# A change to a kernel

A Trainium2 kernel in raw Bass for eight cores. Each change is traced through the code before it is run; then its result is given, and at the end why.

## The inputs

From the reference program:

~~~python
kernel_name = 'mk_prb_d1_jaxref_1024_09bb2d'
def setup_inputs(seed: int = 0):
    np.random.seed(seed)
    _w = jnp.asarray
    def _L0_attn_setup():
        import jax, jax.numpy as jnp
        from jax import lax
        import numpy as np
        import math
        EMBED_DIM = 1024
        NUM_HEADS = 16
        REDUCTION = 2
        key = jax.random.key(seed)
        ks = jax.random.split(key, 11)
        B, N, C = (2, 4096, EMBED_DIM)
        s = 1.0 / math.sqrt(C)
        return {'x': jax.random.normal(ks[0], (B, N, C), jnp.float32), 'q_w': jax.random.normal(ks[1], (C, C), jnp.float32) * s, 'q_b': jax.random.normal(ks[2], (C,), jnp.float32) * s, 'k_w': jax.random.normal(ks[3], (C, C), jnp.float32) * s, 'k_b': jax.random.normal(ks[4], (C,), jnp.float32) * s, 'v_w': jax.random.normal(ks[5], (C, C), jnp.float32) * s, 'v_b': jax.random.normal(ks[6], (C,), jnp.float32) * s, 'conv_w': jax.random.normal(ks[7], (C, 1, 3), jnp.float32) * 0.5, 'conv_b': jax.random.normal(ks[8], (C,), jnp.float32) * 0.1, 'out_w': jax.random.normal(ks[9], (C, C), jnp.float32) * s, 'out_b': jax.random.normal(ks[10], (C,), jnp.float32) * s}
    _L0_attn_in = _L0_attn_setup()
    def _L0_ffn_setup():
        import jax, jax.numpy as jnp
        import numpy as np
        H = 1024
        I = 4096
        E = 4
        LN_EPS = 1e-12
        def _layer_norm(x, gamma, beta, eps=LN_EPS):
            mu = jnp.mean(x, axis=-1, keepdims=True)
            var = jnp.mean(jnp.square(x - mu), axis=-1, keepdims=True)
            return (x - mu) * jax.lax.rsqrt(var + eps) * gamma + beta
        key = jax.random.key(seed)
        ks = jax.random.split(key, 8)
        B, S = (4, 512)
        scale = 0.02
        return {'hidden_states': jax.random.normal(ks[0], (B, S, H), jnp.float32), 'W_router': jax.random.normal(ks[1], (H, E), jnp.float32) * scale, 'W1': jax.random.normal(ks[2], (E, H, I), jnp.float32) * scale, 'b1': jax.random.normal(ks[3], (E, I), jnp.float32) * scale, 'Wo': jax.random.normal(ks[4], (I, H), jnp.float32) * scale, 'bo': jax.random.normal(ks[5], (H,), jnp.float32) * scale, 'ln_gamma': jnp.ones((H,), jnp.float32), 'ln_beta': jnp.zeros((H,), jnp.float32)}
    _L0_ffn_in = _L0_ffn_setup()
    _d = {
        "L0_attn_x": _L0_attn_in["x"],
        "L0_attn_q_w": _L0_attn_in["q_w"],
        "L0_attn_q_b": _L0_attn_in["q_b"],
        "L0_attn_k_w": _L0_attn_in["k_w"],
        "L0_attn_k_b": _L0_attn_in["k_b"],
        "L0_attn_v_w": _L0_attn_in["v_w"],
        "L0_attn_v_b": _L0_attn_in["v_b"],
        "L0_attn_conv_w": _L0_attn_in["conv_w"],
        "L0_attn_conv_b": _L0_attn_in["conv_b"],
        "L0_attn_out_w": _L0_attn_in["out_w"],
        "L0_attn_out_b": _L0_attn_in["out_b"],
        "L0_ffn_W_router": _L0_ffn_in["W_router"],
        "L0_ffn_W1": _L0_ffn_in["W1"],
        "L0_ffn_b1": _L0_ffn_in["b1"],
        "L0_ffn_Wo": _L0_ffn_in["Wo"],
        "L0_ffn_bo": _L0_ffn_in["bo"],
        "L0_ffn_ln_gamma": _L0_ffn_in["ln_gamma"],
        "L0_ffn_ln_beta": _L0_ffn_in["ln_beta"],
    }
    _x0 = _d["L0_attn_x"]
    _d["L0_attn_x"] = jax.random.normal(jax.random.fold_in(jax.random.key(seed), 1), (16, 2048, 1024), dtype=_x0.dtype)
    del _x0
    return _d
~~~

## The kernel

This version passes the check below. Parts that the changes do not touch are left out, as marked.

~~~python
import numpy as np
import contextlib
import concourse.bass as bass
import concourse.mybir as mybir
from concourse.bass_utils import run_bass_kernel_spmd
F32 = mybir.dt.float32
BF16 = mybir.dt.bfloat16
I32 = mybir.dt.int32
U8 = mybir.dt.uint8
AF = mybir.ActivationFunctionType
ALU = mybir.AluOpType
AX = mybir.AxisListType
N_CORES = 8
D = 1024
CC = 8
NE = 4
NIS = 8
# ... lines 18 to 27 left out
class Emitter:
    def __init__(self):
        self.ops = {e: [] for e in ENGS}
    def emit(self, eng, fn, waits=(), incs=()):
        ws = tuple((s, v) for (s, v) in waits if v and v > 0)
# ... lines 33 to 35 left out
    def run(self, eng_name, eng):
        for fn, waits, incs in self.ops[eng_name]:
            for s, v in waits:
# ... lines 39 to 70 left out
        np.asarray(inputs["L0_attn_v_b"], np.float32),
    ], axis=0))
    d["eye"] = np.eye(128, dtype=np.float32)
    d["tri"] = f(np.triu(np.ones((128, 128), np.float32), 1))
    return d
# ... lines 76 to 81 stand in the diff
    NKC = KEYS // 128
    NQB = seq // 512
    NTOK = nb * seq
    TILE = 256
    NJ = (NTOK + NE * (TILE - 1)) // TILE
    NSL = NJ * (TILE // 128)
    NW1SLOT = 6
    NPAIR = NQB * HP
    nc = bass.Bass("TRN2", target_bir_lowering=False)
    def din(name, shape, dt=F32):
        return nc.dram_tensor(name, shape, dt, kind="ExternalInput").ap()
    def dint(name, shape, dt):
        return nc.dram_tensor(name, shape, dt, kind="Internal").ap()
    x_d = din("x", [NTOK, D])
    out_d = nc.dram_tensor("out", [NTOK, D], F32, kind="ExternalOutput").ap()
    qwT_d, kwT_d, vwT_d, owT_d = [din(n, [128, CC * D]) for n in ("qwT", "kwT", "vwT", "owT")]
# ... lines 98 to 101 left out
    b1_d = din("b1", [NE * 128, 32])
    wo_d = din("wo", [NIS, 128, 4 * D])
    rows_d = din("rows", [5, D])
    tri_d, eye_d = din("tri", [128, 128]), din("eye", [128, 128])
    scrW1 = dint("scrW1", [NE * NIS * 128, CC * 512], BF16)
# ... lines 107 to 120 stand in the diff
    sXNB = [mksem(f"sXNB{i}") for i in range(2)]
    sSTL = [mksem(f"sSTL{i}") for i in range(3)]
    sSTS = [mksem(f"sSTS{i}") for i in range(3)]
    sW1 = [mksem(f"sW1_{i}") for i in range(6)]
    sWo = [mksem(f"sWo{i}") for i in range(NIS)]
    sB1 = [mksem(f"sB1_{i}") for i in range(2)]
    sXB = [mksem(f"sXB{i}") for i in range(3)]
    sXG = [mksem(f"sXG{i}") for i in range(2)]
    sXA = [mksem(f"sXA{i}") for i in range(2)]
    sYO = [mksem(f"sYO{i}") for i in range(2)]
    sT, sSC, sV, sG = mksem("sT"), mksem("sSC"), mksem("sV"), mksem("sG")
    own = {"tensor": sT, "scalar": sSC, "vector": sV, "gpsimd": sG}
    E = Emitter()
    K = Tok()
    def op(eng, fn, waits=(), inc=True):
        E.emit(eng, fn, waits=list(waits), incs=[(own[eng], 1)] if inc else [])
        return (own[eng], own[eng].n)
    def dma(eng, fn, sem, waits=()):
        E.emit(eng, fn, waits=list(waits), incs=[(sem, 16)])
        return (sem, sem.n)
# ... lines 141 to 147 left out
    perm = sb("perm", [128, NSL], I32)
# ... lines 149 to 159 left out
    def place(name, shape, dt, off):
        with contextlib.ExitStack() as c:
            if off:
                c.enter_context(nc.sbuf_tensor("pad_" + name, [128, off], U8))
            return c.enter_context(nc.sbuf_tensor(name, shape, dt))
    def bank(name, shape, dt, at):
        with contextlib.ExitStack() as c:
            if at:
                c.enter_context(nc.psum_tensor("pad_" + name, [128, at * 512], F32))
            return c.enter_context(nc.psum_tensor(name, shape, dt))
    KB = 1024
    O_QT, O_KT, O_V, O_OW, O_QW, O_VW, O_KW, O_ROWS = [k * KB for k in (0, 32, 48, 64, 80, 96, 112, 128)]
    O_XNT = 144 * KB
# ... lines 173 to 176 left out
    O_STG = O_RC + 2 * KB
# ... lines 178 to 180 left out
    ow = place("ow", [128, CC * D], BF16, O_OW)
    qw = place("qw", [128, CC * D], BF16, O_QW)
    vw = place("vw", [128, CC * D], BF16, O_VW)
    kw = place("kw", [128, CC * D], BF16, O_KW)
    wrb = place("wrb", [128, NE, D], F32, O_KW)
    row = [place(f"row{i}", [128, D], F32, O_ROWS + i * 4 * KB) for i in range(4)]
    xnT = [place(f"xnT{i}", [128, CC, 520], BF16, O_XNT + i * 8320) for i in range(2)]
# ... lines 188 to 193 left out
    otp = [place(f"otp{i}", [128, HP, 512], BF16, O_OTP + i * 8 * KB) for i in range(2)]
    rc = place("rc", [128, 512], F32, O_RC)
    stg = [place(f"stg{i}", [128, D], F32, O_STG + i * 4 * KB) for i in range(3)]
    ps_s = [bank(f"ps_s{i}", [128, 1024], F32, 2 * i) for i in range(2)]
    ps_q = [bank(f"ps_q{i}", [128, 512], F32, i) for i in range(4)]
    ps_a = [bank(f"ps_a{i}", [128, 512], F32, 4 + 2 * i) for i in range(2)]
    ps_m = [bank(f"ps_m{i}", [128, 512], F32, 5 + 2 * i) for i in range(2)]
    ps_t = {i: bank(f"ps_t{i}", [128, CC, 128], BF16, i) for i in (5, 7)}
    m_const = None
    for dst, src in [(eye_bf, eye_d), (qb_sb, qb_d), (kb_sb, kb_d), (convw_sb, convw_d), (convb_sb, convb_d)]:
        m_const = dma("gpsimd", lambda g, d_=dst, s_=src: g.dma_start(d_[:, :], s_[:, :]), sCONST)
    op("vector", lambda v: v.memset(mhalf[:, :], -0.5))
# ... lines 206 to 213 stand in the diff
    q_last, kv_last, conv_last = {}, {}, {}
    def a_load(gt):
        s_ = ring["n"] % 4
        ring["n"] += 1
        m = dma("sync", lambda s, s_=s_: s.dma_start(row[s_][:, :], x_d[gt * 128:(gt + 1) * 128, :]),
                sX[s_], ring["free"][s_])
        tile_in[gt] = [s_, m]
    def a_stats(gt):
        s_, m = tile_in[gt]
        for h in range(2):
            m2 = op("vector", lambda v, h_=h: v.bn_stats(
                lst[:, s_, 6 * h_:6 * h_ + 6], row[s_][:, h_ * 512:(h_ + 1) * 512]), [m])
        m = op("vector", lambda v: v.bn_aggr(lmv[:, s_, :], lst[:, s_, :]), [m2])
        m = op("vector", lambda v: v.tensor_scalar(
            lrs[:, s_, 0:1], lmv[:, s_, 1:2], LN1_EPS, None, op0=ALU.add), [m])
        m = op("gpsimd", lambda g: g.tensor_tensor(
            lrs[:, s_, 1:2], lrs[:, s_, 0:1], mhalf[:, 0:1], op=ALU.pow), [m])
        tile_in[gt].append(m)
    def a_norm(gt):
        s_, _, m = tile_in[gt]
        x2 = gt % 2
        m = op("vector", lambda v: v.tensor_scalar(
            lrs[:, s_, 2:3], lmv[:, s_, 0:1], lrs[:, s_, 1:2], -1.0, op0=ALU.mult, op1=ALU.mult), [m])
        m1 = op("scalar", lambda s: s.activation(
            row[s_][:, :], row[s_][:, :], AF.Identity, bias=lrs[:, s_, 2:3], scale=lrs[:, s_, 1:2]), [m])
        xn_at[gt] = dma("sync", lambda s: s.dma_start(xn_d[gt * 128:(gt + 1) * 128, :], row[s_][:, :]),
                        sXN[s_], [m1])
        m2 = op("scalar", lambda s: s.copy(xnb[x2][:, :], row[s_][:, :]), [m1] + ring["xnb"][x2])
        xnb_at[gt] = dma("sync", lambda s: s.dma_start(xnb_d[gt * 128:(gt + 1) * 128, :], xnb[x2][:, :]),
                         sXNB[x2], [m2])
        ring["free"][s_] = [xn_at[gt], m2]
        tile_in[gt].append(m2)
    def a_transpose(gt, at):
        b, t = divmod(gt, NT)
        blk, q = t // 4, t % 4
        x2, dst = gt % 2, xnT[(t // 4) % 2]
        gb = b * NQB + blk
        m2 = tile_in[gt][3]
        for cc in range(CC):
            m = op("tensor", lambda t_, c=cc: t_.transpose(
                ps_t[at][:, c, :], xnb[x2][:, c * 128:(c + 1) * 128], eye_bf[:, :]),
                ([m2, m_const] + K.bank[at]) if cc == 0 else [], inc=cc == CC - 1)
        ring["xnb"][x2] = [m, xnb_at[gt]]
        w = [m]
        if gb >= 2:
            w.append(q_last[gb - 2])
        me = op("vector", lambda v: v.tensor_copy(dst[:, :, 8 + q * 128:8 + (q + 1) * 128], ps_t[at][:, :, :]), w)
        K.bank[at] = [me]
        if q == 0 and blk == 0:
            op("vector", lambda v: v.memset(dst[:, :, 7:8], 0.0), w)
        if q == 3:
            xnt_at[gb] = me
            if blk < NQB - 1:
                w = [me]
                if gb >= 1:
                    w.append(q_last[gb - 1])
                op("vector", lambda v: v.tensor_copy(
                    xnT[(blk + 1) % 2][:, :, 7:8], dst[:, :, 519:520]), w)
    qev, kev, vev = {}, {}, {}
    s_last, pv_last = {}, {}
    qr = [0]
    def acc_bank():
        r = qr[0] % 4
        qr[0] += 1
        return r
    xd_free = [[], []]
    conv_m = {}
    def conv(b, blk, cc):
        x = xnT[blk % 2]
        i = cc % 2
        gb = b * NQB + blk
        w = [xnt_at[gb], m_const]
        if cc == 0:
            w = w + xd_free[blk % 2] + ([pv_last[b - 1]] if b else [])
        m = op("vector", lambda v: v.tensor_scalar(
            ctmp[2 * i][:, :], x[:, cc, 7:518:2], convw_sb[:, 3 * cc:3 * cc + 1], convb_sb[:, cc:cc + 1],
            op0=ALU.mult, op1=ALU.add), w)
        m = op("vector", lambda v: v.scalar_tensor_tensor(
            ctmp[2 * i + 1][:, :], x[:, cc, 8:519:2], convw_sb[:, 3 * cc + 1:3 * cc + 2], ctmp[2 * i][:, :],
            op0=ALU.mult, op1=ALU.add), [m])
        conv_m[gb] = op("vector", lambda v: v.scalar_tensor_tensor(
            xd[blk % 2][:, cc, :], x[:, cc, 9:520:2], convw_sb[:, 3 * cc + 2:3 * cc + 3], ctmp[2 * i + 1][:, :],
            op0=ALU.mult, op1=ALU.add), [m])
    def q_group(b, blk, oc):
        gb = b * NQB + blk
        r = acc_bank()
        for cc in range(CC):
            m = op("tensor", lambda t, c=cc: t.matmul(
                ps_q[r][:, :], qw[:, c * D + oc * 128:c * D + (oc + 1) * 128], xnT[blk % 2][:, c, 8:520],
                start=(c == 0), stop=(c == CC - 1)),
                ([W["q"], xnt_at[gb]] + K.bank[r]) if cc == 0 else [], inc=cc == CC - 1)
        q_last[gb] = m
        w = [m, m_const] + ([s_last[(b - 1, blk)]] if b else [])
        qev[(b, blk)] = op("scalar", lambda s: s.activation(
            qT[:, blk, oc, :], ps_q[r][:, :], AF.Identity, bias=qb_sb[:, oc:oc + 1]), w)
        K.bank[r] = [qev[(b, blk)]]
    def k_group(b, blk, oc):
        gb = b * NQB + blk
        r = acc_bank()
        for cc in range(CC):
            m = op("tensor", lambda t, c=cc: t.matmul(
                ps_q[r][:, 0:256], kw[:, c * D + oc * 128:c * D + (oc + 1) * 128], xd[blk % 2][:, c, :],
                start=(c == 0), stop=(c == CC - 1)),
                ([W["k"], conv_m[gb]] + K.bank[r]) if cc == 0 else [], inc=cc == CC - 1)
        kv_last["k", gb] = m
        w = [m, m_const] + ([s_last[(b - 1, NQB - 1)]] if b else [])
        kev[(b, blk)] = op("scalar", lambda s: s.activation(
            kT[:, oc, blk * 256:(blk + 1) * 256], ps_q[r][:, 0:256], AF.Identity, bias=kb_sb[:, oc:oc + 1]), w)
        K.bank[r] = [kev[(b, blk)]]
    def v_group(b, blk, kt, oh):
        gb = b * NQB + blk
        r = acc_bank()
        for cc in range(CC):
            m = op("tensor", lambda t, c=cc: t.matmul(
                ps_q[r][:, :], xd[blk % 2][:, c, kt * 128:(kt + 1) * 128],
                vw[:, c * D + oh * 512:c * D + (oh + 1) * 512], start=(c == 0), stop=(c == CC - 1)),
                ([W["v"], conv_m[gb]] + K.bank[r]) if cc == 0 else [], inc=cc == CC - 1)
        kv_last["v", gb] = m
        xd_free[blk % 2] = [m]
        w = [m, W["vb"]] + ([pv_last[b - 1]] if b else [])
        vev[(b, blk)] = op("vector", lambda v: v.tensor_tensor(
# ... lines 335 to 376 stand in the diff
                    accum_out=lg[:, t_ * NE + e_:t_ * NE + e_ + 1]), [m, W["wr"], q_last[(b + 1) * NQB - 1], (sV, sV.n)])
                ring["free"][s_] = [me]
                yield True
        K.router = me
        for e in range(NE):
            dst = masks_all[:, b * NT * NE + e:(b + 1) * NT * NE:NE]
            first = True
            for j in range(NE):
# ... lines 385 to 387 left out
                to = dst if first else mtmp[:, :]
# ... lines 389 to 394 left out
        K.masks = m
    cast = {"n": 0}
    stn = [0]
    stg_free = [[], [], []]
    out_x = {}
    otp_at, op_last = {}, {}
    def load_out_x(gt):
        s_ = stn[0] % 3
        stn[0] += 1
        out_x[gt] = (s_, dma("sync", lambda s: s.dma_start(stg[s_][:, :], x_d[gt * 128:(gt + 1) * 128, :]),
                             sSTL[s_], stg_free[s_]))
    def out_unit(b, qb, u, si):
        tt, oh = divmod(u, 2)
        gt = b * NT + qb * 4 + tt
        for oc in range(CC):
            m = op("tensor", lambda t, o=oc: t.matmul(
                ps_a[si][:, :], otp[qb % 2][:, o, tt * 128:(tt + 1) * 128],
                ow[:, o * D + oh * 512:o * D + (oh + 1) * 512], start=(o == 0), stop=(o == CC - 1)),
                ([otp_at[(b, qb)], W["o"]] + K.bank[4 + 2 * si]) if oc == 0 else [], inc=oc == CC - 1)
        op_last[(b, qb)] = m
        s_, mx = out_x[gt]
        m = op("vector", lambda v: v.tensor_tensor(
            stg[s_][:, oh * 512:(oh + 1) * 512], ps_a[si][:, :], stg[s_][:, oh * 512:(oh + 1) * 512], op=ALU.add),
# ... lines 418 to 432 stand in the diff
            w = [e_at[g - 2]] if g >= 2 else K.bank[2 * (g % 2)] + K.bank[2 * (g % 2) + 1]
            if hp == 0 and kc == 0:
                w = w + [qev[(b, qb)]]
            if g < NKC:
                w = w + [kev[(b, kc // 2)]]
            for h in range(2):
                m = op("tensor", lambda t, h_=h: t.matmul(
                    ps_s[g % 2][:, h_ * 512:(h_ + 1) * 512],
                    kT[64 * h_:64 * (h_ + 1), hp, kc * 128:(kc + 1) * 128],
                    qT[64 * h_:64 * (h_ + 1), qb, hp, :], start=True, stop=True), w if h == 0 else [], inc=h == 1)
# ... lines 443 to 452 left out
        def values(g):
            P, kc = divmod(g, NKC)
# ... lines 455 to 466 left out
            for h in range(2):
                m = op("tensor", lambda t, h_=h: t.matmul(
                    ps_m[si][64 * h_:64 * (h_ + 1), :], ones64[:, :],
                    pbuf[g % 4][:, h_ * 512:(h_ + 1) * 512], start=(kc == 0), stop=(kc == NKC - 1)),
                    inc=h == 1)
# ... lines 472 to 489 left out
        for g in range(NG):
            P, kc = divmod(g, NKC)
            qb, hp = divmod(P, HP)
            if kc == 0 and cast["n"] < NE * NIS and (P % 4 < 3 if b == 0 else P % 2 == 0):
                cast["n"] += 1
                dma("gpsimd", lambda g_, p_=cast["n"] - 1: g_.dma_start(
                    scrW1[p_ * 128:(p_ + 1) * 128, :], w1_d[p_, :, :]), sCAST, [(sT, sT.n)])
            expo(g)
            if g + 2 < NG:
# ... lines 499 to 510 stand in the diff
        at = [O_XNT]
        def rsb(name, shape, dt=F32):
            t = place("rt_" + name, shape, dt, at[0])
            at[0] += (shape[1] * 4 + 31) // 32 * 32
            return t
        tri = rsb("tri", [128, 128])
        onesf = rsb("ones", [128, 128])
        pre = rsb("pre", [128, NM])
        cum = [rsb(f"cum{i}", [128, NM]) for i in range(2)]
        tot = rsb("tot", [128, NM])
        cnt = rsb("cnt", [128, 4 * NE])
# ... lines 522 to 547 stand in the diff
        op("tensor", lambda t: t.matmul(pp[:, 0, :], tri[:, :], masks_all[:, :], start=True, stop=True),
           [m_tri, K.masks, m_fill] + K.bank[a], inc=False)
        m_pt = op("tensor", lambda t: t.matmul(pp[:, 1, :], onesf[:, :], masks_all[:, :], start=True, stop=True))
        dve(lambda v: v.tensor_copy(pre[:, :], pp[:, 0, :]), [m_pt])
        K.bank[a] = [dve(lambda v: v.tensor_copy(tot[:, :], pp[:, 1, :]))]
        dve(lambda v: v.tensor_copy(cum[0][:, :], tot[:, :]))
        yield "sum"
        cur, sh = 0, 1
        while sh < NTT:
# ... lines 557 to 563 left out
        inc = cum[cur]
# ... lines 565 to 583 left out
        K.texp = dve(lambda v: v.tensor_copy(texp[:, :], jf[:, NJ:2 * NJ]))
        yield "texp"
        dve(lambda v: v.tensor_scalar(cnt[:, 3 * NE:4 * NE], cnt[:, 2 * NE:3 * NE], float(TILE), None, op0=ALU.mult))
        dve(lambda v: v.tensor_tensor(pre[:, :], pre[:, :], inc[:, :], op=ALU.add))
        dve(lambda v: v.tensor_tensor(pre[:, :], pre[:, :], tot[:, :], op=ALU.subtract))
        for e in range(NE):
            dve(lambda v, e_=e: v.tensor_scalar(
                pre[:, e_:NM:NE], pre[:, e_:NM:NE], cnt[:, 3 * NE + e_:3 * NE + e_ + 1], None, op0=ALU.add))
        dve(lambda v: v.tensor_tensor(pre[:, :], pre[:, :], masks_all[:, :], op=ALU.mult))
        dve(lambda v: v.tensor_reduce(posf[:, 0:NTT], pre.rearrange("p (t e) -> p t e", e=NE), axis=AX.X, op=ALU.add))
        yield "slot"
        dve(lambda v: v.tensor_copy(posi[:, 0:NTT], posf[:, 0:NTT]))
        dve(lambda v: v.tensor_scalar(posi[:, NTT:2 * NTT], posi[:, 0:NTT], 7, None, op0=ALU.arith_shift_right))
# ... lines 597 to 611 stand in the diff
    xb = place("ff_xb", [128, 3, 2, D], BF16, O_ROWS)
    xg = place("ff_xg", [128, 2, CC, TILE], BF16, O_XNT)
    it = place("ff_it", [128, 3, 4, TILE], BF16, O_XNT + 8 * KB)
    yb = place("ff_yb", [128, 2, 2, D], F32, O_OW)
    xr = place("ff_xr", [128, 2, 2, D], F32, O_OTP)
    xa = place("ff_xa", [128, 2, D], F32, O_P)
    gam, bet, bo = [place("ff_" + n, [128, D], F32, O_STG + i * 4 * KB) for i, n in enumerate(("gam", "bet", "bo"))]
    pu = [bank(f"ff_pu{i}", [128, 2, TILE], F32, i) for i in range(3)]
    ptr = bank("ff_pt", [128, CC, 128], BF16, 3)
    py = bank("ff_py", [128, 4, 512], F32, 4)
    def row_bc(i):
        return rows_d[i:i + 1, :].broadcast_to([128, D])
    M = {}
    def ffn_rows():
        free = [t for f in stg_free for t in f]
        for dst, i in ((gam, 0), (bet, 1), (bo, 3)):
# ... lines 628 to 630 left out
    u_done, d_done, t_done = {}, {}, {}
    tev, gel, yev, xr_free, xa_free, rs = {}, {}, {}, {}, {}, {}
# ... lines 633 to 636 left out
    def by_expert(s, table, base, rows, step):
# ... lines 638 to 640 left out
        at = s.snap(q, donate=True, min_val=base, max_val=(NE - 1) * step + base)
        view = table[0:rows, :]
        return q, bass.AP(tensor=view.tensor, offset=at, ap=view.ap)
    def dyn_load(s, dst, table, base, step):
        q, src = by_expert(s, table, base, 128, step)
# ... lines 646 to 652 left out
    def load_w1(k):
        j, i = divmod(k, NIS)
        sl = k % NW1SLOT
        if i == 0:
            E.emit("sync", lambda s, j_=j: read_expert(s, j_), waits=[K.texp] if j == 0 else [])
            E.emit("sync", lambda s, j_=j: dyn_load(
                s, b1t[:, j_ % 2, :].bitcast(U8), b1_d.bitcast(U8), 0, 128 * 128),
                waits=[gel[(j - 2, NIS - 1, 1)]] if j >= 2 else [], incs=[(sB1[j % 2], 16)])
            b1_ld[j] = (sB1[j % 2], sB1[j % 2].n)
        E.emit("sync", lambda s, i_=i, sl_=sl: dyn_load(
            s, w1[:, sl_, :].bitcast(U8), scrW1.bitcast(U8), i_ * 128 * CC * 1024, NIS * 128 * CC * 1024),
            waits=[u_done[divmod(k - NW1SLOT, NIS)]] if k >= NW1SLOT else [
                (sCAST, sCAST.n), (q_last[nb * NQB - 1], kv_last["v", nb * NQB - 1], K.router)[k // 2]],
            incs=[(sW1[sl], 16)])
        w1_ld[k] = (sW1[sl], sW1[sl].n)
    def gather_x(j):
        for a in range(2):
            E.emit("gpsimd", lambda g, j_=j, a_=a: g.indirect_dma_start(
                xr[:, j_ % 2, a_, :], None, xn_d[:, :],
                bass.IndirectOffsetOnAxis(perm[:, 2 * j_ + a_:2 * j_ + a_ + 1], 0)),
                waits=[xr_free[(j - 2, a)]] if j >= 2 else [op_last[(nb - 1, NQB - 1)]], incs=[(sXG[j % 2], 16)])
        xr_ld[j] = (sXG[j % 2], sXG[j % 2].n)
    def gather_a(j, a):
        w = [xa_free[(j - 1, a)]] if j >= 1 else [M["bet"]] + [(q, q.n) for q in sSTS]
        E.emit("gpsimd", lambda g, j_=j, a_=a: g.indirect_dma_start(
            xa[:, a_, :], None, xa_d[:, :],
            bass.IndirectOffsetOnAxis(perm[:, 2 * j_ + a_:2 * j_ + a_ + 1], 0)),
            waits=w, incs=[(sXA[a], 16)])
        xa_ld[(j, a)] = (sXA[a], sXA[a].n)
    def gather_b(j):
        for a in range(2):
# ... lines 684 to 690 stand in the diff
        w = w + K.bank[3]
        for cc in range(CC):
            E.emit("tensor", lambda t, j_=j, a_=a, c=cc: t.transpose(
                ptr[:, c, :], xb[:, j_ % 3, a_, c * 128:(c + 1) * 128], eye_bf[:, :]),
                waits=w if cc == 0 else [], incs=[(sT, 1)] if cc == CC - 1 else [])
        t_done[(j, a)] = (sT, sT.n)
        w = [t_done[(j, a)]]
        if j >= 2:
            w.append(u_done[(j - 2, NIS - 1)])
        E.emit("vector", lambda v, j_=j, a_=a: v.tensor_copy(
            xg[:, j_ % 2, :, a_ * 128:(a_ + 1) * 128], ptr[:, :, :]), waits=w, incs=[(sV, 1)])
        tev[(j, a)] = (sV, sV.n)
        K.bank[3] = [tev[(j, a)]]
    def up(j, i):
        k = j * NIS + i
        for h in range(2):
# ... lines 707 to 710 left out
            for q in range(2):
                ic = 2 * h + q
                for cc in range(CC):
                    E.emit("tensor", lambda t, r_=r, q_=q, ic_=ic, c=cc, j_=j, sl=k % NW1SLOT: t.matmul(
                        pu[r_][:, q_, :], w1[:, sl, c * 512 + ic_ * 128:c * 512 + (ic_ + 1) * 128],
                        xg[:, j_ % 2, c, :], start=(c == 0), stop=(c == CC - 1)),
                        waits=w if (q == 0 and cc == 0) else [],
                        incs=[(sT, 1)] if (q == 1 and cc == CC - 1) else [])
            m = (sT, sT.n)
            u_done[(j, i)] = m
            for q in range(2):
# ... lines 722 to 727 left out
                E.emit("scalar", lambda s, r_=r, q_=q, ic_=ic, i_=i, j_=j, k_=k: s.activation(
                    it[:, k_ % 3, ic_, :], pu[r_][:, q_, :], AF.Gelu,
                    bias=b1t[:, j_ % 2, i_ * 4 + ic_:i_ * 4 + ic_ + 1]),
                    waits=w, incs=[(sSC, 1)] if q == 1 else [])
# ... lines 732 to 735 left out
    def down(j, i):
        k = j * NIS + i
        for a in range(2):
            for oh in range(2):
                for ic in range(4):
                    w = []
                    if a == 0 and oh == 0 and ic == 0:
                        w = [gel[(j, i, 1)]]
                        if j == 0:
                            w.append(wo_ld[i])
                    if i == 0 and ic == 0:
                        w = w + ([yev[(j - 1, a, oh)]] if j else K.bank[4 + 2 * a + oh])
                    E.emit("tensor", lambda t, a_=a, o=oh, ic_=ic, i_=i, k_=k: t.matmul(
                        py[:, 2 * a_ + o, :], it[:, k_ % 3, ic_, a_ * 128:(a_ + 1) * 128],
                        wo[:, i_, ic_ * D + o * 512:ic_ * D + (o + 1) * 512],
                        start=(i_ == 0 and ic_ == 0), stop=(i_ == NIS - 1 and ic_ == 3)),
                        waits=w, incs=[(sT, 1)] if (a == 1 and oh == 1 and ic == 3) else [])
        d_done[(j, i)] = (sT, sT.n)
    def finish(j):
        p = j % 2
        def v1(fn, waits=()):
            E.emit("vector", fn, waits=waits, incs=[(sV, 1)])
# ... lines 758 to 766 left out
        for a in range(2):
# ... lines 768 to 776 left out
            E.emit("gpsimd", lambda g, a_=a: g.tensor_tensor(
                rsd[:, 2 + a_:3 + a_], rsd[:, a_:a_ + 1], mhalf[:, a_:a_ + 1], op=ALU.pow),
                waits=[m], incs=[(sG, 1)])
            rs[a] = (sG, sG.n)
        for a in range(2):
# ... lines 782 to 788 left out
            E.emit("gpsimd", lambda g, y_=y, j_=j, a_=a: g.indirect_dma_start(
                out_d[:, :], bass.IndirectOffsetOnAxis(perm[:, 2 * j_ + a_:2 * j_ + a_ + 1], 0), y_, None,
                bounds_check=NTOK - 1, oob_is_err=False), waits=[m], incs=[(sYO[p], 16)])
# ... lines 792 to 797 left out
    def load_wo(i):
        w = s_last[(nb - 1, 2 if i < 3 else 3)] if i < 6 else pv_last[nb - 1]
        wo_ld[i] = dma("gpsimd", lambda g: g.dma_start(wo[:, i, :], wo_d[i, :, :]), sWo[i], [w])
    def ffn(tail):
        for a in range(2):
            transpose_x(0, a)
# ... lines 804 to 813 stand in the diff
                        gather_b(3)
                        for j_ in range(2):
                            gather_x(j_)
                            gather_a(0, j_)
# ... lines 818 to 824 stand in the diff
                if i == 6 and j + 4 < NJ:
# ... lines 826 to 841 stand in the diff
        if P >= NPAIR - 4:
            gt = NT + P - (NPAIR - 4)
            if kc == 1:
                a_stats(gt)
            elif kc == 4:
# ... lines 847 to 863 stand in the diff
                M["rt"] = True
                for j in range(3):
                    gather_b(j)
                for i in range(3):
                    if P >= 3 * HP:
                        load_wo(i)
        elif "rt" in M and "w1" not in M and P >= 3 * HP:
            M["w1"] = True
# ... lines 872 to 878 left out
    E.emit("sync", None, waits=[(sYO[0], sYO[0].n), (sYO[1], sYO[1].n)])
# ... lines 880 to 905 left out
~~~

## The check

Each version is built for the chip and then run in the instruction-level simulator with its race detector on. The run must end, and the outputs must be finite and agree with the reference within bounds. A version can fail by a data race, a semaphore race, a deadlock, NaN or inf, wrong values, a read of memory that it has not written, or a refusal by the build. The simulator fills memory that was never written with NaN and refuses most reads of bytes that still belong to an earlier tile.

## Change 1, to the kernel above

~~~diff
--- before.py
+++ after.py
@@ -76,6 +76,7 @@
 class Tok:
     def __init__(self):
         self.bank = {i: [] for i in range(8)}
+        self.store = []
 def build_nc(seq=2048, nb=2, debug=False):
     NT = seq // 128
     KEYS = seq // 2
@@ -107,14 +108,12 @@
     xn_d = dint("xn_d", [NTOK + 128, D], F32)
     xnb_d = dint("xnb_d", [NTOK + 128, D], BF16)
     xa_d = dint("xa_d", [NTOK + 128, D], F32)
-    perm_d = dint("perm_d", [NSL * 128, 1], I32)
     st = contextlib.ExitStack()
     def sb(name, shape, dt):
         return st.enter_context(nc.sbuf_tensor(name, shape, dt))
     def mksem(name):
         return Sem(st.enter_context(nc.semaphore(name)), name)
-    sCONST, sCAST, sROW, sPERM = [mksem(n) for n in ("sCONST", "sCAST", "sROW", "sPERM")]
-    sRT, sRT2, sRT3 = [mksem(n) for n in ("sRT", "sRT2", "sRT3")]
+    sCONST, sCAST, sROW, sRT, sRT2 = [mksem(n) for n in ("sCONST", "sCAST", "sROW", "sRT", "sRT2")]
     sWQ, sWK, sWV, sWO, sWR, sVB = [mksem(n) for n in ("sWQ", "sWK", "sWV", "sWO", "sWR", "sVB")]
     sX = [mksem(f"sX{i}") for i in range(4)]
     sXN = [mksem(f"sXN{i}") for i in range(4)]
@@ -206,8 +205,7 @@
     m_ones = op("vector", lambda v: v.memset(ones64[:, :], 1.0))
     def load_w(dst, src, sem, waits=()):
         return dma("gpsimd", lambda g: g.dma_start(dst[:, :], src[:, :]), sem, waits)
-    W = {"q": load_w(qw, qwT_d, sWQ), "k": load_w(kw, kwT_d, sWK),
-         "v": load_w(vw, vwT_d, sWV), "o": load_w(ow, owT_d, sWO)}
+    W = {}
     ring = {"n": 0, "free": [[], [], [], []], "xnb": [[], []]}
     tile_in = {}
     xn_at, xnb_at, xnt_at = {}, {}, {}
@@ -335,42 +333,37 @@
             v_sb[:, 2 * blk + kt, oh * 512:(oh + 1) * 512], ps_q[r][:, :],
             vb_bc[:, oh * 512:(oh + 1) * 512], op=ALU.add), w)
         K.bank[r] = [vev[(b, blk)]]
-    def project(b, tail):
+    def project(b, order, todo):
         W["vb"] = dma("sync", lambda s: s.dma_start(vb_bc[:, :], rows_d[4:5, :].broadcast_to([128, D])), sVB,
                       [pv_last[b - 1]] if b else [])
-        for blk in range(NQB):
-            nxt = [b * NT + 4 * (blk + 1) + t for t in range(4)] if blk + 1 < NQB else []
-            todo = {}
-            def at(g, fn):
-                todo.setdefault(g, []).append(fn)
-            for c in range(CC):
-                at(c, lambda c_=c: conv(b, blk, c_))
-            for t, gt in enumerate(nxt):
-                at((0, 1, 2, 3)[t], lambda g_=gt: a_load(g_))
-                at((2, 6, 9, 11)[t], lambda g_=gt: a_stats(g_))
-                at((6, 9, 13, 15)[t], lambda g_=gt: a_norm(g_))
-                at((8, 12, 16, 18)[t], lambda g_=gt, t_=t: a_transpose(g_, (5, 7)[t_ % 2]))
-            if blk == 0:
-                for u, fn in enumerate(tail):
-                    at(1 + u, fn)
-            groups = [lambda o=oc: q_group(b, blk, o) for oc in range(CC)]
-            groups += [lambda o=oc: k_group(b, blk, o) for oc in range(CC)]
-            groups += [lambda k=kt, o=oh: v_group(b, blk, k, o) for kt in range(2) for oh in range(2)]
-            for g, grp in enumerate(groups):
-                for fn in todo.get(g, []):
+        for kind, blk in order:
+            for i in range(4 if kind == "v" else 8):
+                for fn in todo.get((kind, blk, i), []):
                     fn()
-                grp()
+                if kind == "q":
+                    q_group(b, blk, i)
+                elif kind == "k":
+                    k_group(b, blk, i)
+                else:
+                    v_group(b, blk, i // 2, i % 2)
         for e in range(NE):
             W["wr"] = dma("sync", lambda s, e_=e: s.dma_start(
                 wrb[:, e_, :], wr_d[e_:e_ + 1, :].broadcast_to([128, D])), sWR,
                 [kv_last["k", b * NQB + NQB - 1]])
     def router(b):
-        for t in range(NT):
-            gt = b * NT + t
+        got = {}
+        def fetch(t):
             s_ = ring["n"] % 4
             ring["n"] += 1
-            m = dma("sync", lambda s, s_=s_, g_=gt: s.dma_start(row[s_][:, :], xn_d[g_ * 128:(g_ + 1) * 128, :]),
-                    sX[s_], ring["free"][s_] + [xn_at[gt]])
+            gt = b * NT + t
+            got[t] = (s_, dma("sync", lambda s: s.dma_start(row[s_][:, :], xn_d[gt * 128:(gt + 1) * 128, :]),
+                              sX[s_], ring["free"][s_] + [xn_at[gt]]))
+        for t in range(3):
+            fetch(t)
+        for t in range(NT):
+            if t + 3 < NT:
+                fetch(t + 3)
+            s_, m = got[t]
             for e in range(NE):
                 me = op("vector", lambda v, s_=s_, e_=e, t_=t: v.scalar_tensor_tensor(
                     dump[:, :], row[s_][:, :], 1.0, wrb[:, e_, :], op0=ALU.mult, op1=ALU.mult,
@@ -418,15 +411,19 @@
             [m, mx])
         K.bank[4 + 2 * si] = [m]
         if oh == 1:
-            st_ = dma("sync", lambda s: s.dma_start(xa_d[gt * 128:(gt + 1) * 128, :], stg[s_][:, :]), sSTS[s_], [m])
-            stg_free[s_] = [st_]
-            if gt + 2 < (b + 1) * NT:
-                load_out_x(gt + 2)
+            K.store.append((b, gt, s_, m))
+    def flush_stores():
+        for b, gt, s_, m in K.store:
+            stg_free[s_] = [dma("sync", lambda s, g_=gt, s_=s_: s.dma_start(
+                xa_d[g_ * 128:(g_ + 1) * 128, :], stg[s_][:, :]), sSTS[s_], [m])]
+            if gt + 3 < (b + 1) * NT:
+                load_out_x(gt + 3)
+        K.store = []
     def attention(b, side):
         NG = NPAIR * NKC
         s_at, e_at, pv_at = {}, {}, {}
-        load_out_x(b * NT)
-        load_out_x(b * NT + 1)
+        for t in range(3):
+            load_out_x(b * NT + t)
         def scores(g):
             P, kc = divmod(g, NKC)
             qb, hp = divmod(P, HP)
@@ -499,12 +496,18 @@
                 scores(g + 2)
             if kc == 5 and qb >= 1:
                 out_unit(b, qb - 1, hp, (P + 1) % 2)
+            if kc == 1:
+                flush_stores()
             side(P, kc)
             values(g)
         for i in range(4):
             K.bank[i] = [e_at[NG - 1]]
     def out_tail(b):
-        return [lambda u_=u: out_unit(b, NQB - 1, u_, u_ % 2) for u in range(2 * 4)]
+        def unit(u):
+            out_unit(b, NQB - 1, u, u % 2)
+            if u % 2 == 0 or u == 7:
+                flush_stores()
+        return [lambda u_=u: unit(u_) for u in range(2 * 4)]
     def route():
         NTT = nb * NT
         NM = NTT * NE
@@ -522,26 +525,31 @@
         cnti = rsb("cnti", [128, NE], I32)
         posf = rsb("posf", [128, 4 * NTT])
         posi = rsb("posi", [128, 2 * NTT], I32)
-        tok = rsb("tok", [128, NTT], I32)
-        fill = rsb("fill", [128, NSL], I32)
+        ioti = rsb("ioti", [128, 128], I32)
+        iota = rsb("iota", [128, 128])
+        tokc = rsb("tokc", [128, 2])
+        slot = rsb("slot", [128, 3 * NSL])
         jio = rsb("jio", [1, NJ], I32)
         jf = rsb("jf", [1, 3 * NJ])
         zero = place("rt_zero", [128, D], F32, O_XNT + 12416)
+        ohl = place("rt_ohl", [128, NTT, 128], BF16, O_ROWS)
+        ohr = place("rt_ohr", [128, NTT, 3, NSL], BF16, O_ROWS + 8 * KB)
         def dve(fn, waits=()):
             return op("vector", fn, list(waits) + [(sV, sV.n)])
         m0 = q_last[nb * NQB - 1]
         m_tri = dma("sync", lambda s: s.dma_start(tri[:, :], tri_d[:, :]), sRT, [m0, (sV, sV.n)])
-        m_tok = op("gpsimd", lambda g: g.iota(tok[:, :], [[128, NTT]], base=0, channel_multiplier=1),
-                   [m0, (sV, sV.n)])
+        m_io = op("gpsimd", lambda g: g.iota(ioti[:, :], [[1, 128]], base=0, channel_multiplier=0),
+                  [m0, (sV, sV.n)])
         m_jio = op("gpsimd", lambda g: g.iota(jio[:, :], [[1, NJ]], base=0, channel_multiplier=0))
+        m_pio = op("gpsimd", lambda g: g.iota(posi[:, 0:1], [[1, 1]], base=0, channel_multiplier=1))
         dve(lambda v: v.memset(onesf[:, :], 1.0), [m0])
-        dve(lambda v: v.memset(fill[:, :], NTOK))
+        dve(lambda v: v.tensor_copy(iota[:, :], ioti[:, :]), [m_io])
+        dve(lambda v: v.tensor_copy(tokc[:, 0:1], posi[:, 0:1]), [m_pio])
         m_fill = dve(lambda v: v.memset(zero[:, :], 0.0))
-        for dst, src in [(perm_d.rearrange("(p t) o -> p (t o)", p=128), fill[:, :]),
-                         (xn_d[NTOK:NTOK + 128, :], zero[:, :]),
+        for dst, src in [(xn_d[NTOK:NTOK + 128, :], zero[:, :]),
                          (xa_d[NTOK:NTOK + 128, :], zero[:, :]),
                          (xnb_d[NTOK:NTOK + 128, :], zero[:, 0:D // 2].bitcast(BF16))]:
-            m_filled = dma("sync", lambda s, d_=dst, s_=src: s.dma_start(d_, s_), sRT2, [m_fill])
+            K.pads = dma("sync", lambda s, d_=dst, s_=src: s.dma_start(d_, s_), sRT2, [m_fill])
         yield "prep"
         a = K.at
         pp = bank("rt_ps", [128, 2, NM], F32, a)
@@ -597,15 +605,38 @@
         dve(lambda v: v.tensor_copy(posf[:, NTT:2 * NTT], posi[:, NTT:2 * NTT]))
         dve(lambda v: v.tensor_scalar(posf[:, 2 * NTT:3 * NTT], posf[:, NTT:2 * NTT], -128.0, None, op0=ALU.mult))
         dve(lambda v: v.tensor_tensor(posf[:, 2 * NTT:3 * NTT], posf[:, 2 * NTT:3 * NTT], posf[:, 0:NTT], op=ALU.add))
-        dve(lambda v: v.tensor_scalar(posf[:, 2 * NTT:3 * NTT], posf[:, 2 * NTT:3 * NTT], float(NSL), None, op0=ALU.mult))
-        dve(lambda v: v.tensor_tensor(posf[:, 2 * NTT:3 * NTT], posf[:, 2 * NTT:3 * NTT], posf[:, NTT:2 * NTT], op=ALU.add))
-        m_adr = dve(lambda v: v.tensor_copy(posi[:, 0:NTT], posf[:, 2 * NTT:3 * NTT]))
+        lo, hi = posf[:, 2 * NTT:3 * NTT], posf[:, NTT:2 * NTT]
+        def over(ap, n, m):
+            return ap.rearrange("p (t o) -> p t o", o=1).broadcast_to([128, n, m])
+        def under(ap, n, m):
+            return ap.rearrange("p (o t) -> p o t", o=1).broadcast_to([128, n, m])
+        yield "slot"
+        H = NTT // 2
+        dve(lambda v: v.tensor_tensor(
+            ohr[:, :, 2, :], over(hi, NTT, NSL), under(iota[:, 0:NSL], NTT, NSL), op=ALU.is_equal), [K.router])
+        dve(lambda v: v.tensor_scalar(ohr[:, :, 1, :], ohr[:, :, 2, :], tokc[:, 0:1], None, op0=ALU.mult))
+        yield "right"
+        dve(lambda v: v.tensor_tensor(
+            ohr[:, :, 0, :], ohr[:, :, 2, :], over(iota[:, 0:NTT], NTT, NSL), op=ALU.mult))
+        dve(lambda v: v.tensor_tensor(
+            ohl[:, 0:H, :], over(lo[:, 0:H], H, 128), under(iota[:, :], H, 128), op=ALU.is_equal))
+        yield "left"
+        m_oh = dve(lambda v: v.tensor_tensor(
+            ohl[:, H:NTT, :], over(lo[:, H:NTT], H, 128), under(iota[:, :], H, 128), op=ALU.is_equal))
+        yield "left"
+        a = K.at
+        pq = bank("rt_pq", [128, 3 * NSL], F32, a)
         for t in range(NTT):
-            m = dma("gpsimd", lambda g, t_=t: g.indirect_dma_start(
-                perm_d[:, :], bass.IndirectOffsetOnAxis(posi[:, t_:t_ + 1], 0), tok[:, t_:t_ + 1], None),
-                sRT3, [m_adr, m_tok, m_filled] if t == 0 else [])
-        K.perm = dma("gpsimd", lambda g: g.dma_start(
-            perm[:, :], perm_d.rearrange("(p t) o -> p (t o)", p=128)), sPERM, [m])
+            m = op("tensor", lambda t_, k=t: t_.matmul(
+                pq[:, :], ohl[:, k, :], ohr[:, k, :, :].rearrange("p a s -> p (a s)"),
+                start=(k == 0), stop=(k == NTT - 1)), [m_oh] + K.bank[a] if t == 0 else [], inc=t == NTT - 1)
+        K.bank[a] = [dve(lambda v: v.tensor_copy(slot[:, :], pq[:, :]), [m])]
+        dve(lambda v: v.scalar_tensor_tensor(
+            slot[:, 0:NSL], slot[:, 0:NSL], 128.0, slot[:, NSL:2 * NSL], op0=ALU.mult, op1=ALU.add))
+        dve(lambda v: v.tensor_scalar(
+            slot[:, 2 * NSL:3 * NSL], slot[:, 2 * NSL:3 * NSL], -float(NTOK), float(NTOK), op0=ALU.mult, op1=ALU.add))
+        dve(lambda v: v.tensor_tensor(slot[:, 0:NSL], slot[:, 0:NSL], slot[:, 2 * NSL:3 * NSL], op=ALU.add))
+        K.perm = dve(lambda v: v.tensor_copy(perm[:, :], slot[:, 0:NSL]))
         yield "perm"
     wo = place("ff_wo", [128, NIS, 4 * D], BF16, O_QT)
     w1 = place("ff_w1", [128, NW1SLOT, CC * 512], BF16, O_QW)
@@ -684,7 +715,7 @@
             E.emit("gpsimd", lambda g, j_=j, a_=a: g.indirect_dma_start(
                 xb[:, j_ % 3, a_, :], None, xnb_d[:, :],
                 bass.IndirectOffsetOnAxis(perm[:, 2 * j_ + a_:2 * j_ + a_ + 1], 0)),
-                waits=[t_done[(j - 3, a)]] if j >= 3 else [K.perm, K.router] + [(q, q.n) for q in sXNB + sXN], incs=[(sXB[j % 3], 16)])
+                waits=[t_done[(j - 3, a)]] if j >= 3 else [K.perm, K.pads] + [(q, q.n) for q in sXNB + sXN], incs=[(sXB[j % 3], 16)])
         xb_ld[j] = (sXB[j % 3], sXB[j % 3].n)
     def transpose_x(j, a):
         w = [xb_ld[j]]
@@ -804,10 +835,10 @@
         for j in range(NJ):
             for i in range(NIS):
                 up(j, i)
-                if j == 0 and i < 2:
-                    for fn in tail[4 * i:4 * i + 4]:
+                if j == 0 and i < 3:
+                    for fn in tail[3 * i:3 * i + 3]:
                         fn()
-                    if i == 1:
+                    if i == 2:
                         ffn_rows()
                         for i_ in range(3, NIS):
                             load_wo(i_)
@@ -818,7 +849,10 @@
                 if i == 0 and j >= 1:
                     down(j - 1, NIS - 1)
                     finish(j - 1)
-                elif i >= 1:
+                elif i == 2 and j == 0:
+                    down(0, 0)
+                    down(0, 1)
+                elif i >= 2 or i >= 1 and j >= 1:
                     down(j, i - 1)
                 if i in (4, 6) and j + 1 < NJ:
                     transpose_x(j + 1, (i - 4) // 2)
@@ -826,16 +860,48 @@
                     gather_b(j + 4)
         down(NJ - 1, NIS - 1)
         finish(NJ - 1)
+    def later(todo, at, fn):
+        todo.setdefault(at, []).append(fn)
     for t in range(4):
         a_load(t)
-    for t in range(4):
+    W["q"] = load_w(qw, qwT_d, sWQ)
+    for t in range(6):
         a_stats(t)
         a_norm(t)
-        a_transpose(t, (5, 7)[t % 2])
-    project(0, [])
+        if t < 4:
+            a_transpose(t, (5, 7)[t % 2])
+            a_load(t + 4)
+    W["k"] = load_w(kw, kwT_d, sWK, [W["q"]])
+    todo = {}
+    for t in range(2):
+        later(todo, ("q", 0, t), lambda t_=t: a_stats(6 + t_))
+    for blk, tr, nrm in ((1, (("q", 0, 1), ("q", 0, 3), ("q", 0, 5), ("q", 0, 7)), None),
+                         (2, (("k", 1, 0), ("k", 1, 3), ("k", 1, 6), ("v", 1, 1)), (("k", 0, 2), ("k", 0, 4))),
+                         (3, (("k", 2, 1), ("k", 2, 4), ("k", 2, 7), ("v", 2, 1)), (("q", 2, 2), ("q", 2, 5)))):
+        for t in range(2):
+            if nrm:
+                later(todo, nrm[t], lambda g_=4 * blk + t: a_norm(g_))
+        for t in range(4):
+            later(todo, tr[t], lambda g_=4 * blk + t, t_=t: a_transpose(g_, (5, 7)[t_ % 2]))
+            if t < 2:
+                later(todo, tr[t], lambda g_=4 * blk + t + 2: a_norm(g_))
+    for t in range(4):
+        later(todo, ("q", 1, t), lambda t_=t: a_load(8 + t_))
+        later(todo, ("q", 1, 4 + t), lambda t_=t: a_stats(8 + t_))
+        later(todo, ("k", 1, (1, 2, 4, 6)[t]), lambda t_=t: a_load(12 + t_))
+        later(todo, (("q", 2, 0), ("q", 2, 3), ("q", 2, 6), ("k", 2, 0))[t], lambda t_=t: a_stats(12 + t_))
+    for c in range(CC):
+        for blk, at in ((0, ("q", 0, c)), (1, ("k", 0, c)), (2, ("q", 2, c)), (3, ("q", 3, c))):
+            later(todo, at, lambda b_=blk, c_=c: conv(0, b_, c_))
+    def next_w(name, dst, src, sem, after):
+        W[name] = load_w(dst, src, sem, [W[after]])
+    later(todo, ("q", 1, 0), lambda: next_w("v", vw, vwT_d, sWV, "k"))
+    later(todo, ("k", 1, 0), lambda: next_w("o", ow, owT_d, sWO, "v"))
+    project(0, [("q", 0), ("q", 1), ("k", 0), ("v", 0), ("k", 1), ("v", 1),
+                ("q", 2), ("k", 2), ("v", 2), ("q", 3), ("k", 3), ("v", 3)], todo)
     r0 = router(0)
     def side0(P, kc):
-        if kc in (1, 2, 3) and "k1" not in M and not next(r0, False):
+        if kc in (2, 3, 6) and "k1" not in M and not next(r0, False):
             M["k1"] = W["k"] = load_w(kw, kwT_d, sWK, [K.router])
             for t in range(4):
                 a_load(NT + t)
@@ -847,17 +913,33 @@
                 a_norm(gt)
             elif kc == 6:
                 a_transpose(gt, 5 + 2 * ((P + 1) % 2))
+                a_load(gt + 4)
     attention(0, side0)
-    project(1, out_tail(0))
+    todo = {}
+    for blk in range(NQB):
+        groups = [("q", blk, g) for g in range(8)] + [("k", blk, g) for g in range(8)] + [("v", blk, g) for g in range(4)]
+        for c in range(CC):
+            later(todo, groups[c], lambda b_=blk, c_=c: conv(1, b_, c_))
+        for t in range(4):
+            gt = NT + 4 * (blk + 1) + t
+            if blk < NQB - 1:
+                later(todo, groups[(2, 6, 9, 11)[t]], lambda g_=gt: a_stats(g_))
+                later(todo, groups[(6, 9, 13, 15)[t]], lambda g_=gt: a_norm(g_))
+                later(todo, groups[(8, 12, 16, 18)[t]], lambda g_=gt, t_=t: a_transpose(g_, (5, 7)[t_ % 2]))
+            if blk < NQB - 2:
+                later(todo, groups[(8, 12, 16, 18)[t]], lambda g_=gt: a_load(g_ + 4))
+    for u, fn in enumerate(out_tail(0)):
+        later(todo, ("q", 0, u + 1) if u < 7 else ("k", 0, 0), fn)
+    project(1, [(k, blk) for blk in range(NQB) for k in "qkv"], todo)
     r1, rt = router(1), route()
     def side1(P, kc):
         K.at = 5 + 2 * ((P + 1) % 2)
         if P == 0 and kc == 2:
             next(rt)
-        elif kc in (1, 2, 3, 4) and "r1" not in M:
+        elif kc in (2, 3, 6) and "r1" not in M:
             if not next(r1, False):
                 M["r1"] = True
-        elif "r1" in M and "rt" not in M and (kc == 6 or "rs" in M and kc in (1, 2, 3)):
+        elif "r1" in M and "rt" not in M and (kc == 6 or "rs" in M and kc in (2, 3, 4)):
             M["rs"] = True
             step = next(rt)
             if step == "perm":
~~~

### Trace

1. Hunks in order.
- `Tok` gains `store`.
- `perm_d`, `sPERM` and `sRT3` go.
- The four up-front weight loads become `W = {}`, filled later.
- `project` takes an `order` and a `todo` keyed (kind, blk, index). The conv/transposes/norm placement moves out of it.
- `router` prefetches three rows over four slots.
- `out_unit` queues its store. `flush_stores` issues it and loads `gt + 3`.
- `route` builds the permutation from one-hots (`ohl`, `ohr`), a matmul into `rt_pq` and DVE arithmetic.
- `gather_b` waits on `K.perm, K.pads`.
- The FFN tail is spread over i = 0..2, and down(0,0) moves to i = 2.
- The top level builds the `todo` of batch 0 (block 1 transposed during q of block 0), the `todo` of batch 1, and new side slots.

2. Weights. `q_group` needs W["q"], set before the prologue. W["k"] is set before `project`. W["v"] is set at ("q",1,0), ahead of ("v",0). W["o"] is set at ("k",1,0), ahead of attention. Each load waits on the previous load's full count of 16 on its own semaphore. The cost is queueing on gpsimd, with no cycle.

3. Row ring. The prologue runs stats and norm for t = 0..5 and loads t+4 for t < 4. Tile 4 takes slot 0, after `a_norm(0)` set `free[0]`. Tile 8 loads at ("q",1,0), after norm(4). Tile 12 loads at ("k",1,1), slot 0, after norm(8) at ("k",0,2). Tile 15 loads at ("k",1,6), after norm(11) at ("k",1,3). Each slot is released before reuse.

4. `xnb` has two buffers. norm(4) needs transpose(2) and norm(5) needs transpose(3), both in the prologue. norm(6) is queued right after transpose(4), and norm(12) at ("q",2,2) follows transpose(10) at ("k",1,6). The lifetimes close.

5. xnT halo. Two facts set it up. `a_transpose` with q == 3 and blk < 3 emits a vector copy into `xnT[(blk + 1) % 2][:, :, 7:8]` from `dst[:, :, 519:520]`, waiting `[me, q_last[gb - 1]]`. `conv` reads `x[:, cc, 7:518:2]`, which includes column 7. Is column 7 of a buffer always finished with before the copy for two blocks later?
- Block 0 uses xnT[0], with column 7 set to 0.0. Block 1 uses xnT[1]. Block 1's last tile is gt = 7, placed by `tr` at ("q", 0, 7). Its copy writes xnT[(1+1)%2] = xnT[0], column 7, all eight channel chunks.
- conv(0, 0, c) is placed at ("q", 0, c), so conv(0,0,7) is also at ("q",0,7). `later` appends, and the transpose loop runs before the `for c in range(CC)` loop. The list at ("q",0,7) is therefore a_transpose(7), then conv(0,0,7).
- The vector queue gets the evacuation `me`, then the halo copy into xnT[0][:, 0..7, 7], then the `tensor_scalar` reading xnT[0][:, 7, 7:518:2].

6. Does a wait order that read after the halo copy? For cc = 7, `w = [xnt_at[gb], m_const]` with gb = 0. `xnt_at[0]` is the sV value of transpose(3)'s evacuation, from the prologue, well below the copy's value. The cc == 0 extras do not apply. The halo copy raises sV, but the conv never waits for that value. The copy and the read overlap at chunk 7, column 7, and nothing covers the pair. The Trainium skill's VectorE page says that the DRAIN does not make a same-engine read-after-write safe and that a semaphore is needed. The kernel itself waits `me` before the halo copy reads column 519. Queue position does not close this.

7. Are the other blocks the same? Block 2's last tile, gt = 11, is at ("v",1,1) and writes xnT[1] column 7. conv(0,1,c) ran at ("k",0,c), before it. Block 3 makes no copy. In batch 1 conv runs in groups 0..7 and the last transpose is in group 18. Only conv(0,0,7) is exposed. It is also wrong in content: it should see the zero pad and instead sees token 1023, or the old zero. That touches channels 896..1023 of one key among 1024, so the output moves little, and a value mismatch is doubtful.

8. `xd`. conv(0,1,·) writes xd[1] during k of block 0, which reads xd[0]. conv block 2 waits `xd_free[0]`, set by v of block 0. conv block 3 waits xd_free[1], set by v of block 1. These hold.

9. Stores. For gt = 0 the store is queued at oh = 1 and flushed at the next kc == 1, and the load of gt 3 waits on that store in the same slot 0. In the tail, u = 2 flushes gt 12 and loads gt 15, and u = 7 flushes gt 15. The sixteen loads leave `stn` at 16, so batch 1 starts in slot 1, whose last store (gt 13) is in `stg_free`. No use precedes its load.

10. Router. Fetches 0, 1, 2 fill three slots. At t = 0 fetch(3) takes the fourth, and at t = 1 fetch(4) takes the slot of t = 0, whose `free` was set at the end of that turn. This holds.

11. Route. NJ = 19, NSL = 38. `ohl` is 32*128*2 = 8192 B and ends exactly where `ohr` starts. `ohr` is 32*3*38*2 = 7296 B. The listed rsb sizes sum to 5,824 B, below the `zero` offset of 12416. The first write to the row area waits `K.router`. `pq` is 114 fp32 columns, inside one bank. The bf16 operands are 0/1, partition numbers up to 127 and tile numbers up to 31, all exact. `slot` becomes 128*tile + partition, plus NTOK where empty. `posi[:, 0:1]` from `m_pio` is waited by its copy. The perm gathers wait K.perm, the last DVE step.

12. FFN start. `it` has three slots. up(0,0..2) fill them, and down(0,0) and down(0,1) are emitted at i = 2 after the tail slices 0:3, 3:6, 6:8, so the tail's banks 4 and 6 are released first. No cycle appears.

13. Weighing. The certain fault is in step 6: a vector write to xnT[0] column 7 followed by a vector read with no wait between, on every schedule and early in the run. The halo's wrong value comes from the same place and is too small to be the likelier report. The forecast is a data race on the xnT[0] halo column. The main doubt is whether the detector counts a same-engine pair.

Verdict before the run: it fails with a data race (chance of passing: 14 in 100).

### Result

The version failed with a data race.

~~~text
RaceCondition: Single-core race (core 0)
READ(xnT0) without proper synchronization with prior op WRITE(xnT0) which is DVE instruction #74, but this READ is only synchronized with DVE instructions through #73.
Prior Instruction I-4948 : DVE TensorCopy out=[dt.bfloat16@xnT0_set+7:[[4160, 128], [520, 8]]] in=[dt.bfloat16@xnT1_set+519:[[4160, 128], [520, 8]]]  update:S[sV]++1
Current Instruction I-4951 : DVE TensorScalarPtr out=[dt.float32@ctmp2_set:[[256, 128], [1, 256]]] in=[dt.bfloat16@xnT0_set+3647:[[4160, 128], [2, 256]], dt.float32@convw_sb_set+21:[[24, 128], [1, 1]], dt.float32@convb_sb_set+7:[[8, 128], [1, 1]]] op0=AluOpType.mult reverse0=False op1=AluOpType.add reverse1=False apply_transpose=False is_tensor_scalar_addr=False is_scalar_tensor_tensor=False is_tensor_tensor_scan=False negate_second_output=False  update:S[sV]++1
~~~

## Trying a fix

Step 6 of the trace found this fault: DVE #74 (I-4948) is the halo copy of `a_transpose(7)`, and I-4951 is `conv(0,0,7)`, covered only through #73. Registering block 0's convs ahead of the transposes at ("q", 0, 7) restores the required order.

~~~diff
--- before.py
+++ after.py
@@ -874,4 +874,7 @@
     W["k"] = load_w(kw, kwT_d, sWK, [W["q"]])
     todo = {}
+    for c in range(CC):
+        for blk, at in ((0, ("q", 0, c)), (1, ("k", 0, c)), (2, ("q", 2, c)), (3, ("q", 3, c))):
+            later(todo, at, lambda b_=blk, c_=c: conv(0, b_, c_))
     for t in range(2):
         later(todo, ("q", 0, t), lambda t_=t: a_stats(6 + t_))
@@ -891,7 +894,4 @@
         later(todo, ("k", 1, (1, 2, 4, 6)[t]), lambda t_=t: a_load(12 + t_))
         later(todo, (("q", 2, 0), ("q", 2, 3), ("q", 2, 6), ("k", 2, 0))[t], lambda t_=t: a_stats(12 + t_))
-    for c in range(CC):
-        for blk, at in ((0, ("q", 0, c)), (1, ("k", 0, c)), (2, ("q", 2, c)), (3, ("q", 3, c))):
-            later(todo, at, lambda b_=blk, c_=c: conv(0, b_, c_))
     def next_w(name, dst, src, sem, after):
         W[name] = load_w(dst, src, sem, [W[after]])
~~~

The last conv of block 0 now reads the zero pad before the copy, and the copy waits `me`, a later sV count than that read, so the overwrite is ordered. Convs of other blocks only move ahead of stats or norms in their slots, and their inputs are already emitted. No semaphore or space is added. The remaining risk is a second fault in the new route or the FFN start, which the early race hid. Chance of passing: 77 in 100.

The patched version passed the check.

The run confirms that, with block 0's convs registered first, no race or wrong value remains that the check finds; the patched version was not run on a chip. The patch cures the fault: `me` counts past the read, and the copy waits for `me`. It gives up having tile transposes 4 to 7 ahead of the convs in their slots. Placing tile 7's transpose at ("q", 1, 0) would also put the copy after the convs. No run tested that.

## Why change 1 failed

A write on the vector queue is ordered before a later read on that queue by a wait that covers the write's count or by an explicit drain, not by queue position, and a column may be overwritten only after its last reader of the earlier value. The first half, but for the drain, is the rule that the trace takes from the VectorE page. Before the change conv sat in groups 0 to 7 and the next block's last transpose in group 18, so the copy followed every read of column 7.

A chip can be harmed, though a stale read of the old zero would happen to give the right value. A copy that lands in time gives block 0 token 1023 in place of the zero pad.

So the repair had to move the read ahead of the copy. A wait in conv(0, 0, 7) for the copy would have removed the race but made the wrong value certain.

The trace in hindsight. Steps 5 and 6 decided it. Step 2 has one loose sentence: "Each load waits on the previous load's full count". `W["q"] = load_w(qw, qwT_d, sWQ)` has no wait; only the "k", "v" and "o" loads wait on a predecessor. This does not touch the fault. The result settles the doubt of step 13: the checker does count a same-engine pair. The estimate in step 7 that the wrong halo value moves the output little was not tested, since the race was reported first and the patched version no longer has that value. The pass of the patched version agrees with steps 8 to 12, which found no fault in `xd`, the stores, the router, the route or the FFN start.

To carry over. When a change interleaves one block's transposes with the previous block's compute, check each side write the producer makes into the other buffer against readers of that buffer placed at the same or a later point, on one engine too: both the wait and the value they should see.
